# A change to a kernel

A Trainium2 kernel in raw Bass. Each change is traced through the code before it is run; then its result is given, and at the end why.

## The inputs

From the reference program:

~~~python
kernel_name = 'mk_audio_tower_d1_tok_audfeat256_r4_0cbbad'
~~~

The reference program's inputs, by name, type and shape:

~~~text
x: float32 [64, 1, 10240]
L0_tok_conv0_w: float32 [128, 1, 10]
L0_tok_conv0_b: float32 [128]
L0_tok_conv1_w: float32 [128, 128, 8]
L0_tok_conv1_b: float32 [128]
L0_tok_conv2_w: float32 [128, 128, 4]
L0_tok_conv2_b: float32 [128]
L0_tok_conv3_w: float32 [128, 128, 4]
L0_tok_conv3_b: float32 [128]
L0_tok_n0_w: float32 [128]
L0_tok_n0_b: float32 [128]
L0_tok_n1_w: float32 [128]
L0_tok_n1_b: float32 [128]
L0_tok_n2_w: float32 [128]
L0_tok_n2_b: float32 [128]
L0_tok_n3_w: float32 [128]
L0_tok_n3_b: float32 [128]
L0_tok_n4_w: float32 [128]
L0_tok_n4_b: float32 [128]
L0_tok_mlp_w1: float32 [128, 512]
L0_tok_mlp_b1: float32 [512]
L0_tok_mlp_w2: float32 [512, 512]
L0_tok_mlp_b2: float32 [512]
L0_tok_mlp_w3: float32 [512, 1]
L0_tok_mlp_b3: float32 [1]
L0_attn_wq: float32 [1024, 64]
L0_attn_wkv: float32 [128, 64]
L0_attn_wo: float32 [64, 1024]
L0_attn_q_norm_w: float32 [64]
L0_attn_k_norm_w: float32 [64]
L0_ffn_gamma: float32 [64]
L0_ffn_beta: float32 [64]
L0_ffn_Wr: float32 [64, 8]
L0_ffn_br: float32 [8]
L0_ffn_W1: float32 [8, 64, 128]
L0_ffn_b1: float32 [8, 128]
L0_ffn_W2: float32 [8, 128, 64]
L0_ffn_b2: float32 [8, 64]
~~~

## The kernel

This version passes the check below. Parts that the changes do not touch are left out, as marked.

~~~python
from contextlib import ExitStack, contextmanager
import numpy as np
import concourse.bass as bass
from concourse import mybir
F32 = mybir.dt.float32
BF16 = mybir.dt.bfloat16
F32R = mybir.dt.float32r
U32 = mybir.dt.uint32
ALU = mybir.AluOpType
ACT = mybir.ActivationFunctionType
AX_X = mybir.AxisListType.X
B = 64
L = 10240
C = 128
# ... lines 15 to 18 left out
NH, DH = 16, 64
# ... lines 20 to 22 left out
PAIRS = B // 2
QUADS = B // 4
# ... lines 25 to 49 left out
def audio_tower(nc, A, out):
    const_at, n_const = offsets(CONSTS)
    with ExitStack() as ctx:
        def sb(name, shape, dt=F32):
            return ctx.enter_context(nc.sbuf_tensor(name, shape, dt))
        def sem(name):
            return ctx.enter_context(nc.semaphore(name))
        ps = ctx.enter_context(nc.psum_tensor("ps", [128, 8, 512], F32))
        const = sb("const", [128, n_const])
        K = {name: const[:, a:a + n] for name, (a, n) in const_at.items()}
        par = sb("par", [128, len(PARAMS)])
        P_ = {name: par[:, n:n + 1] for n, name in enumerate(PARAMS)}
# ... lines 62 to 64 left out
        wqkv = sb("wqkv", [2 * DH, NH * DH + 2 * DH])
        wo = sb("wo", [128, NH // 2, DH])
# ... lines 67 to 84 left out
        epsc = sb("epsc", [128, 2])
# ... lines 86 to 88 left out
        cs = sb("cs", [128, 2, B])
        mv = sb("mv", [128, B, 2])
        rstd = sb("rstd", [128, B])
# ... lines 92 to 103 left out
        with nc.Block() as block:
            @block.sync
            def _(sp):
# ... lines 107 to 118 left out
                for j in range(TILES):
                    rows, groups = slice(j * SR, min((j + 1) * SR, GR)), slice(j * PER, min((j + 1) * PER, NG))
# ... lines 121 to 130 left out
            def _(ve):
                ve.memset(epsc[:, 0:1], EPS).then_inc(su_v, 1)
                ve.memset(epsc[:, 1:2], EPS_RMS).then_inc(su_v, 1)
                ve.wait_ge(ld_const, 64)
                ve.tensor_reduce(w0mean[:], w0[:], AX_X, ALU.add).then_inc(su_v, 1)
# ... lines 136 to 139 left out
                ve.tensor_tensor(w0[:], w0[:], w0mean[:].unsqueeze(2).to_broadcast([GR, NG + 1, C]),
                                 ALU.subtract).then_inc(su_v, 1)
                ve.tensor_copy(identb[:], K["ident"]).then_inc(su_v, 1)
                ve.tensor_copy(maskb[:], K["mask"].unsqueeze(1).to_broadcast([128, 4, 128])).then_inc(su_v, 1)
                ve.wait_ge(ld_conv, 16)
                ve.tensor_reduce(wmean[:], w123[:], AX_X, ALU.add).then_inc(su_v, 1)
# ... lines 146 to 148 left out
                ve.tensor_tensor(w123[:], w123[:], wmean[:].unsqueeze(2).to_broadcast([128, 16, C]),
# ... lines 150 to 159 left out
                ve.tensor_tensor(w0[:, 0:NG, :], w0[:, 0:NG, :], g0r[:].unsqueeze(1).to_broadcast([GR, NG, C]), ALU.mult
# ... lines 161 to 181 left out
        V = dict(ps=ps, K=K, P=P_, w0s=w0s, w123h=w123h, w123l=w123l, onesr=onesr,
                 gram=gram, bcen=bcen, epsc=epsc, mw1=mw1, mw2=mw2, mcol=mcol,
# ... lines 184 to 198 left out
        with ExitStack() as tok:
            V["h3"] = tok.enter_context(nc.sbuf_tensor("h3", [128, B * T3], F32))
            with phase_semaphores() as phase_sem:
                conv_phase(nc, A, V, phase_sem)
            V["h4"] = tok.enter_context(nc.sbuf_tensor("h4", [128, B, TN], F32))
# ... lines 204 to 207 left out
def conv_phase(nc, A, V, sem):
    ps, K, P_, epsc, bcen = V["ps"], V["K"], V["P"], V["epsc"], V["bcen"]
    w0s, w123h, w123l, onesr = (V[n] for n in ("w0s", "w123h", "w123l", "onesr"))
    gram, h3 = V["gram"], V["h3"]
    Y0, YA, YB, Y2, Y3, VB, XB = 0, 2, 3, 4, 5, 6, 7
    CHUNK = 2 * GC
    with ExitStack() as ctx:
        def sb(name, shape, dt=F32):
            return ctx.enter_context(nc.sbuf_tensor(name, shape, dt))
# ... lines 217 to 225 left out
        NORMS = ("1a", "1b", "2", "3")
        WIDTH = {"1a": T1, "1b": T1, "2": 2 * T2, "3": 2 * T3}
        BIAS = {"1a": 0, "1b": 0, "2": 1, "3": 2}
        Y = {s: ps[:, b, 0:WIDTH[s]] for s, b in (("1a", YA), ("1b", YB), ("2", Y2), ("3", Y3))}
        sq = {s: sb("sq" + s, [128, WIDTH[s]]) for s in NORMS}
        sqh = {s: sb("sqh" + s, [128, WIDTH[s]], F32R) for s in NORMS}
        sql = {s: sb("sql" + s, [128, WIDTH[s]], F32R) for s in NORMS}
        rs = sq
# ... lines 234 to 261 left out
        with nc.Block() as block:
            @block.sync
            def _(sp):
# ... lines 265 to 268 left out
                def stack(i):
# ... lines 270 to 274 left out
                    for j in range(TILES):
                        rows = slice(j * SR, min((j + 1) * SR, GR))
# ... lines 277 to 287 left out
            def _(pe):
# ... lines 289 to 293 left out
                def statu(i):
# ... lines 295 to 297 left out
                    pe.matmul(ps[0:GR, XB, :], gram[:], x8[:, i % 2, :], start=True, stop=True).then_inc(s_u, 1)
                def statv(i):
                    pe.wait_ge(s_gx, i + 1)
                    pe.matmul(ps[0:GR, XB, :], K["blkones"][0:GR, 0:GR], gx[:], start=True, stop=True
# ... lines 302 to 357 left out
            def _(ac):
# ... lines 359 to 371 left out
                def square(s):
                    def f(i):
# ... lines 374 to 376 left out
                        ac.activation(sq[s][:], Y[s], ACT.Square, bias=bcen[:, BIAS[s]:BIAS[s] + 1]
                                      ).then_inc(s_sq[s], 1)
                    return f
                def rsqrt(s):
                    def f(i):
                        ac.wait_ge(s_var[s], i + 1)
                        ac.activation(rs[s][:], ps[:, VB, 0:WIDTH[s]], ACT.Ln, bias=epsc[:, 0:1],
                                      scale=1.0 / (C - 1)).then_inc(s_ln[s], 1)
                        ac.wait_ge(s_ln[s], i + 1)
                        ac.activation(rs[s][:], rs[s][:], ACT.Exp, scale=-0.5).then_inc(s_rs[s], 1)
                    return f
                def rsqrt0(i):
# ... lines 389 to 391 left out
                    ac.activation(r0[:], ps[0:GR, XB, :], ACT.Ln, bias=K["eps0"][0:GR, :]).then_inc(s_ln0, 1)
                    ac.wait_ge(s_ln0, i + 1)
                    ac.activation(r0[:], r0[:], ACT.Exp, scale=-0.5).then_inc(s_r0, 1)
                def relu(s):
                    def f(i):
                        ac.wait_ge(s_yn[s], i + 1)
                        ac.activation(rs[s][:], rs[s][:], ACT.Relu, bias=P_["e" + s[0]], scale=P_["g" + s[0]]
                                      ).then_inc(s_act[s], 1)
                    return f
                def relu3(i):
                    ac.wait_ge(s_yn["3"], i + 1)
                    ac.activation(h3[:, i * 2 * T3:(i + 1) * 2 * T3], rs["3"][:], ACT.Relu, bias=P_["e3"],
                                  scale=P_["g3"]).then_inc(s_act["3"], 1)
# ... lines 405 to 410 left out
            def _(ve):
# ... lines 412 to 414 left out
                def product(i):
# ... lines 416 to 418 left out
                    ve.tensor_tensor(gx[:], ps[0:GR, XB, :], x8[:, i % 2, :], ALU.mult).then_inc(s_gx, 1)
# ... lines 420 to 438 left out
                def split_sq(s):
                    def f(i):
# ... lines 441 to 443 left out
                        high, low = split(ve, sqh[s][:], sql[s][:], sq[s][:])
# ... lines 445 to 454 left out
                def split_next(s):
                    def f(i):
# ... lines 457 to 459 left out
                        if s == "2":
# ... lines 461 to 463 left out
                            odd = [(oh[:, :, :, k], ol[:, :, :, k], x[:, :, :, 1 - k]) for k in range(2)]
                        else:
# ... lines 466 to 468 left out
                            odd = [(oh[:, :, k], ol[:, :, k], x[:, :, 1 - k]) for k in range(2)]
                        pairs = [split(ve, *o) for o in odd]
# ... lines 471 to 482 left out
            def _(po):
                def copy_edge(to, frm):
                    one = K["ones"][:, 0:1]
                    if len(frm.shape) > 2:
                        one = K["ones"][:, 0:2].unsqueeze(2)
# ... lines 488 to 514 left out
def importance_pool_phase(nc, V, sem):
    ps, K, P_, epsc = V["ps"], V["K"], V["P"], V["epsc"]
# ... lines 517 to 519 left out
    ZB, WB, IB, TB, PB = (0, 1), (2, 3), 4, 5, (6, 7)
# ... lines 521 to 525 left out
    at_m3 = {4 * i + 5: i for i in range(QUADS)}
# ... lines 527 to 537 left out
    SLOTS = range(-4, max(at_stat4) + 1)
    with ExitStack() as ctx:
        def sb(name, shape, dt=F32):
            return ctx.enter_context(nc.sbuf_tensor(name, shape, dt))
# ... lines 542 to 549 left out
        ex, imp, impn, rtot = (sb(n, [128, B]) for n in ("mex", "imp", "impn", "rtot"))
# ... lines 551 to 559 left out
        lrs = sb("plrs", [128, B])
        names = ("w", "xh", "xl", "l1", "z1", "zh", "zl", "l2", "z2", "acc", "m3", "ex", "imp", "tot", "cum", "cs",
                 "part", "wm", "turn", "hT", "pool", "st", "pm", "pl", "pr", "wx", "xt", "h4", "st4", "mv", "all")
        S = {n: sem("m_" + n) for n in names}
        with nc.Block() as block:
            @block.tensor
            def _(pe):
# ... lines 567 to 571 left out
                def layer1(i, m):
# ... lines 573 to 577 left out
                    at = slice(m * 128, (m + 1) * 128)
                    three_passes(pe, ps[:, ZB[m % 2], :], w1h[:, at], w1l[:, at], xh[:, i % 2, :], xl[:, i % 2, :],
                                 True, True).then_inc(S["l1"], 1)
                def layer2(i, m):
# ... lines 582 to 586 left out
                    at = slice(m * 128, (m + 1) * 128)
# ... lines 588 to 600 left out
                def totals(g):
                    a, b = GROUPS[g]
                    pe.wait_ge(S["imp"], 5 * g + 3)
                    pe.matmul(ps[:, IB, B:B + 4 * (b - a)], K["ones"], imp[:, 4 * a:4 * b], start=True, stop=True,
                              skip_group_check=True).then_inc(S["tot"], 1)
                def cumulate(g):
# ... lines 607 to 609 left out
                    pe.matmul(ps[:, IB, 2 * B:2 * B + n], K["stri"], impn[:, 4 * a:4 * b], start=True, stop=True,
                              skip_group_check=True)
                    pe.matmul(ps[:, IB, 2 * B + n:2 * B + 2 * n], K["tri"], impn[:, 4 * a:4 * b], start=True,
                              stop=True, skip_group_check=True).then_inc(S["cum"], 1)
                def turn(i):
                    turn_bank_free()
                    for r in range(4):
                        at = (4 * i + r) * T3
                        last = pe.transpose(ps[:, TB, r * C:(r + 1) * C], h3[:, at:at + T3], K["ident"])
# ... lines 619 to 633 left out
                def back(i):
                    turn_bank_free()
                    pe.wait_ge(S["wx"], i + 1)
                    for n in range(2):
                        last = pe.transpose(ps[:, TB, n * C:(n + 1) * C], wx[:, i % 2, n, :], K["ident"])
# ... lines 639 to 641 left out
                for s in SLOTS:
                    i, m = s // 4, s % 4
                    if i + 1 < QUADS:
                        layer1(i + 1, m)
                    if 0 <= i < QUADS:
# ... lines 647 to 660 left out
            def _(ac):
                def gelu1(i, m):
# ... lines 663 to 666 left out
                    ac.activation(z1f[:, m, :], ps[:, ZB[m % 2], :], ACT.Gelu, bias=mcol[:, m:m + 1]
                                  ).then_inc(S["z1"], 1)
                def gelu2(i, m):
# ... lines 670 to 673 left out
                    ac.activation(z2[:, m, :], ps[:, WB[m % 2], :], ACT.Gelu, bias=mcol[:, 4 + m:5 + m]
                                  ).then_inc(S["z2"], 1)
                def negative_exp(g):
                    a, b = GROUPS[g]
                    ac.wait_ge(S["m3"], b)
                    ac.activation(ex[:, 4 * a:4 * b], ps[:, IB, 4 * a:4 * b], ACT.Exp, bias=nb3[:], scale=-1.0
                                  ).then_inc(S["ex"], 1)
                def rsqrt(g):
                    a, b = GROUPS[g]
                    at = slice(2 * a, 2 * b)
                    ac.wait_ge(S["pm"], b)
                    ac.activation(pl[:, at], pm[:, at, 1], ACT.Ln, bias=epsc[:, 0:1], scale=float(C) / (C - 1)
                                  ).then_inc(S["pl"], 1)
                    ac.wait_ge(S["pl"], g + 1)
                    ac.activation(pr[:, at], pl[:, at], ACT.Exp, scale=-0.5).then_inc(S["pr"], 1)
                def keep_turned(i):
# ... lines 690 to 692 left out
                    ac.activation(hT[:, i % 2, :], ps[:, TB, :], ACT.Copy).then_inc(S["hT"], 1)
                def relu(i):
                    ac.wait_ge(S["xt"], i + 1)
                    ac.activation(h4[:, 4 * i:4 * i + 4, :], ps[:, TB, 0:2 * C].rearrange("p (r n) -> p r n", r=4),
                                  ACT.Relu, bias=P_["e4"], scale=P_["g4"]).then_inc(S["h4"], 1)
                ac.preload_act_table_set("gelu_and_others")
                for s in SLOTS:
                    i, m = s // 4, s % 4
                    if i + 1 < QUADS:
                        gelu1(i + 1, m)
                    if s in at_exp or s in at_norm:
# ... lines 704 to 708 left out
                        if i < QUADS:
# ... lines 710 to 714 left out
                    if 0 <= i < QUADS:
                        gelu2(i, m)
                ac.wait_ge(S["mv"], QUADS)
                ac.activation(lrs[:], mv[:, :, 1], ACT.Ln, bias=epsc[:, 0:1]).then_inc(S["all"], 1)
                ac.wait_ge(S["all"], 1)
                ac.activation(rstd[:], lrs[:], ACT.Exp, scale=-0.5).then_inc(S["all"], 1)
                ac.wait_ge(S["all"], 2)
            @block.vector
            def _(ve):
# ... lines 724 to 751 left out
                def sigmoid(g):
                    at = slice(4 * GROUPS[g][0], 4 * GROUPS[g][1])
                    ve.wait_ge(S["ex"], g + 1)
                    ve.tensor_scalar(ex[:, at], ex[:, at], 1.0, None, ALU.add).then_inc(S["imp"], 1)
                    ve.wait_ge(S["imp"], 5 * g + 1)
                    ve.reciprocal(impn[:, at], ex[:, at]).then_inc(S["imp"], 1)
                    ve.wait_ge(S["imp"], 5 * g + 2)
                    ve.tensor_scalar(imp[:, at], impn[:, at], EPS, None, ALU.add).then_inc(S["imp"], 1)
                def share(g):
                    a, b = GROUPS[g]
                    at = slice(4 * a, 4 * b)
                    ve.wait_ge(S["tot"], g + 1)
                    ve.reciprocal(rtot[:, at], ps[:, IB, B:B + 4 * (b - a)]).then_inc(S["imp"], 1)
# ... lines 765 to 767 left out
                def keep_sums(g):
# ... lines 769 to 771 left out
                    ve.tensor_copy(cs[:, :, 4 * a:4 * b], ps[:, IB, 2 * B:2 * B + 2 * n].rearrange(
# ... lines 773 to 818 left out
                for s in SLOTS:
                    i, m = s // 4, s % 4
                    if i + 1 < QUADS:
                        split_z(i + 1, m)
                    if m == 2 and 2 <= i + 2 < QUADS:
# ... lines 824 to 836 left out
                    if 0 <= i < QUADS:
                        weigh(i, m)
                ve.wait_ge(S["all"], 2)
            @block.gpsimd
            def _(po):
                for i in range(QUADS):
                    g, k = home[i]
                    po.wait_ge(S["cs"], g + 1)
                    if i >= 1:
                        po.wait_ge(S["wm"], i)
                    items = slice(4 * i, 4 * i + 4)
                    po.tensor_tensor(part[:], cs[:, :, items].unsqueeze(3).to_broadcast([128, 2, 4, TN]),
                                     K["iota"].unsqueeze(1).unsqueeze(1).to_broadcast([128, 2, 4, TN]),
                                     ALU.subtract).then_inc(S["part"], 1)
                    po.wait_ge(S["part"], 3 * i + 1)
                    po.tensor_scalar(part[:, :, :, 0:TN - 1], part[:, :, :, 0:TN - 1], 0.0, 1.0, ALU.max, ALU.min
                                     ).then_inc(S["part"], 1)
                    po.tensor_scalar(part[:, :, :, TN - 1:TN], part[:, :, :, TN - 1:TN], 0.0, None, ALU.max
                                     ).then_inc(S["part"], 1)
                    po.wait_ge(S["part"], 3 * i + 3)
                    if i >= 2:
                        po.wait_ge(S["pool"], i - 1)
                    po.tensor_tensor(wm[:, i % 2, :, :], part[:, 1, :, :], part[:, 0, :, :], ALU.subtract
                                     ).then_inc(S["wm"], 1)
def attention_phase(nc, V, sem):
    ps, K, epsc = V["ps"], V["K"], V["epsc"]
    h4, mv, rstd = V["h4"], V["mv"], V["rstd"]
    wqkv, wo, wqk, identb, maskb = V["wqkv"], V["wo"], V["wqk"], V["identb"], V["maskb"]
# ... lines 865 to 878 stand in the diff
    at_kadd = by_slot(QUADS, lambda q: first(q) + 3)
    at_ksq = by_slot(QUADS, lambda q: first(q) + 4)
    at_ksum = by_slot(QUADS, lambda q: first(q) + 5)
# ... lines 882 to 896 stand in the diff
        wh = sb("wh", [2 * DH, QK + 2 * DH], F32R)
        wl = sb("wl", [2 * DH, QK + 2 * DH], F32R)
        xc = sb("axc", [T, 4, DH])
        xf = sb("axf", [T, 4, DH])
        xn = sb("axn", [T, 2, 4, 2, DH], F32R)
        xT = sb("axT", [2 * DH, 2, NT], F32R)
        ka = sb("aka", [T, 4, DH])
        kb = sb("akb", [T, 4, DH])
        kr = sb("akr", [T, 4, DH])
        ks = sb("aks", [T, 4, DH])
        km = sb("akm", [T, 4, DH])
        kss, kln, rk = (sb(n, [T, 4]) for n in ("akss", "akln", "ark"))
        kn = sb("akn", [T, 4, 2, DH])
        kT = sb("akT", [2 * DH, 2, 4, 2, T])
        vs = sb("avs", [T, 2, 4, DH])
        t1 = sb("at1", [T, 2, 8 * DH])
        t2 = sb("at2", [T, 2, 8 * DH])
        qr = sb("aqr", [T, 2, 8 * DH])
# ... lines 915 to 924 stand in the diff
        pT = sb("apT", [T, NH, T])
        oT = V["h3"][:].rearrange("p (a h r t) -> p a h r t", a=2, h=HH, r=4)
        ysb = sb("aysb", [2 * DH, NT])
        yt = sb("ayt", [T, 4, DH])
# ... lines 929 to 935 stand in the diff
            @block.tensor
            def _(pe):
                readers = []
                def x_bank_free():
                    for name, n in readers:
                        pe.wait_ge(S[name], n)
                    readers.clear()
                def x_t(q):
                    x_bank_free()
                    pe.wait_ge(S["xn"], q + 1)
                    for r in range(4):
                        last = pe.transpose(ps[:, XB, r * T:(r + 1) * T],
                                            xn[:, q % 2, r, :, :].rearrange("p a d -> p (a d)").bitcast(F32), K["ident"])
                    last.then_inc(S["xt"], 1)
                    readers.append(("xa", q + 1))
                def k_v(q):
                    x_bank_free()
                    pe.wait_ge(S["xa"], q + 1)
                    for r in range(4):
                        x = xT[:, q % 2, r * T:(r + 1) * T]
                        out = ps[:, XB, r * 2 * DH:(r + 1) * 2 * DH]
                        pe.matmul(out, x, wh[:, QK:QK + 2 * DH], start=True, stop=False, skip_group_check=True)
                        last = pe.matmul(out, x, wl[:, QK:QK + 2 * DH], start=False, stop=True, skip_group_check=True)
                    last.then_inc(S["kv"], 1)
                    readers.append(("vs", q + 1))
                def k_t(q):
                    x_bank_free()
                    pe.wait_ge(S["kn"], q + 1)
                    for r in range(4):
                        last = pe.transpose(ps[:, XB, r * T:(r + 1) * T], kn[:, r, :, :].rearrange("p a d -> p (a d)"),
                                            K["ident"])
                    last.then_inc(S["kt"], 1)
                    readers.append(("kT", q + 1))
# ... lines 969 to 975 stand in the diff
                    pe.matmul(ps[:, QB[h], :], x, wh[:, h * 512:(h + 1) * 512], start=True, stop=False)
                    pe.matmul(ps[:, QB[h], :], x, wl[:, h * 512:(h + 1) * 512], start=False, stop=True
# ... lines 978 to 997 stand in the diff
                        last = pe.matmul(bank[:, p * 2 * T:(p + 1) * 2 * T], qT[:, i % 2, 2 * k + p, :],
                                         kT[:, i // 4 % 2, i % 4, :, :].rearrange("p a s -> p (a s)"), start=False,
                                         stop=True, skip_group_check=True)
                    last.then_inc(S["s"], 1)
                def p_t(n):
                    i, k = n // 4, n % 4
                    if n >= 1:
                        pe.wait_ge(S["pT"], n)
                    pe.wait_ge(S["pn"], n + 1)
                    for h in range(4):
                        last = pe.transpose(ps[:, TB, h * T:(h + 1) * T], pb[:, i % 2, 4 * k + h, :], K["ident"])
                    last.then_inc(S["pt"], 1)
                def p_v(m):
                    i, h = m // 2, m % 2
                    if m >= 1:
                        pe.wait_ge(S["oT"], m)
                    if i % 4 == 0 and h == 0:
                        pe.wait_ge(S["vs"], i // 4 + 1)
                    pe.wait_ge(S["pT"], 2 * m + 2)
                    for odd in range(2):
                        last = pe.matmul(ps[64 * odd:64 * odd + 64, OB, :], vs[:, i // 4 % 2, i % 4, :],
                                         pT[:, 8 * h + odd:8 * h + 8:2, :], start=True, stop=True)
                    last.then_inc(S["pv"], 1)
                def w_o(q, c):
                    if c == 0:
                        x_bank_free()
                        pe.wait_ge(S["oT"], 8 * q + 8)
                    for odd in range(2):
                        p = 2 * c + odd
                        last = pe.matmul(ps[64 * odd:64 * odd + 64, XB, :], wo[:, p, :],
                                         oT[:, q % 2, p, :, :].rearrange("p a t -> p (a t)"), start=(c == 0),
                                         stop=(c == 3), skip_group_check=True)
                    if c == 3:
                        last.then_inc(S["wo"], 1)
                        readers.append(("y", q + 1))
                def turn(q):
                    x_bank_free()
                    for r in range(4):
                        last = pe.transpose(ps[:, XB, r * T:(r + 1) * T], ysb[:, r * T:(r + 1) * T], K["ident"])
                    last.then_inc(S["tr"], 1)
                    readers.append(("res", q + 1))
                pe.wait_ge(S["set"], 3)
                for u in SLOTS:
                    if 0 <= u < PARTS:
                        scores(u)
                    if u in at_pt:
                        p_t(at_pt[u])
                    if u in at_q:
                        project(at_q[u])
                    if u in at_qt:
                        q_t(at_qt[u])
# ... lines 1049 to 1051 left out
                        k_v(at_kv[u])
                    if u in at_kt:
                        k_t(at_kt[u])
                    if u in at_wo:
                        w_o(*at_wo[u])
                    if u in at_tr:
                        turn(at_tr[u])
                    if u in at_pv:
                        p_v(at_pv[u])
            @block.vector
            def _(ve):
                def rope(out_a, out_b, x, n):
                    cos = K["ropec"].unsqueeze(1).to_broadcast([T, n, DH])
                    sin = K["ropes"].unsqueeze(1).to_broadcast([T, n, DH])
                    ve.tensor_tensor(out_a, x, cos, ALU.mult)
                    ve.tensor_tensor(out_b[:, :, 0:half], x[:, :, half:DH], sin[:, :, 0:half], ALU.mult)
                    return ve.tensor_tensor(out_b[:, :, half:DH], x[:, :, 0:half], sin[:, :, half:DH], ALU.mult)
                def rope_q(m):
                    i, h = m // 2, m % 2
                    ve.wait_ge(S["q"], m + 1)
                    if i >= 1:
                        ve.wait_ge(S["qr"], m - 1)
                    rope(t1[:, h, :].rearrange("p (h d) -> p h d", h=8), t2[:, h, :].rearrange("p (h d) -> p h d", h=8),
                         ps[:, QB[h], :].rearrange("p (h d) -> p h d", h=8), 8).then_inc(S["rope"], 1)
                def rope_k(q):
                    ve.wait_ge(S["kv"], q + 1)
                    if q >= 1:
                        ve.wait_ge(S["ka"], q)
                    kv = ps[:, XB, :].rearrange("p (r d) -> p r d", r=4)
                    rope(ka[:], kb[:], kv[:, :, 0:DH], 4).then_inc(S["kp"], 1)
                    if q >= 2:
                        ve.wait_ge(S["pv"], 8 * (q - 1))
                    ve.tensor_copy(vs[:, q % 2, :, :], kv[:, :, DH:2 * DH]).then_inc(S["vs"], 1)
                def sum_k(q):
                    ve.wait_ge(S["ks"], q + 1)
                    if q >= 1:
                        ve.wait_ge(S["kln"], q)
                    ve.tensor_reduce(kss[:], ks[:], AX_X, ALU.add).then_inc(S["kss"], 1)
# ... lines 1090 to 1112 stand in the diff
                    if n >= 8:
                        ve.wait_ge(S["pn"], n - 7)
                    ve.reciprocal(rc[:, i % 2, 4 * k:4 * k + 4], sm[:, i % 2, 4 * k:4 * k + 4]).then_inc(S["rc"], 1)
                def p_copy(n):
                    i, k = n // 4, n % 4
                    ve.wait_ge(S["pt"], n + 1)
                    if i >= 1:
                        ve.wait_ge(S["pv"], 2 * (i - 1) + k // 2 + 1)
                    ve.tensor_copy(pT[:, 4 * k:4 * k + 4, :], ps[:, TB, :].rearrange("p (h t) -> p h t", h=4)
                                   ).then_inc(S["pT"], 1)
                def residual(q):
                    h = h4[:, 4 * q:4 * q + 4, :]
                    ve.wait_ge(S["tr"], q + 1)
                    if q >= 1:
                        ve.wait_ge(S["res"], q)
                    turned = ps[:, XB, :].rearrange("p (r a d) -> p r a d", r=4, a=2)
                    ve.tensor_tensor(yt[:], turned[:, :, 0, :], h, ALU.add).then_inc(S["yt"], 1)
                    ve.wait_ge(S["yt"], q + 1)
                    ve.tensor_tensor(h, turned[:, :, 1, :], yt[:], ALU.add).then_inc(S["res"], 1)
                def statistics(q):
                    ve.wait_ge(S["res"], q + 1)
                    if q >= 1:
                        ve.wait_ge(S["mv"], q)
                    for r in range(4):
                        last = ve.bn_stats(st[:, r, :], h4[:, 4 * q + r, :])
                    last.then_inc(S["st"], 1)
                    ve.wait_ge(S["st"], q + 1)
# ... lines 1140 to 1148 left out
                for u in SLOTS:
# ... lines 1150 to 1155 left out
                    if u in at_q:
                        rope_q(at_q[u])
                    if u - 1 in at_q:
                        sum_q(at_q[u - 1])
# ... lines 1160 to 1163 left out
                    if u in at_tr:
                        residual(at_tr[u])
                    if u - 2 in at_tr:
                        statistics(at_tr[u - 2])
                ve.wait_ge(S["all"], 2)
            @block.scalar
            def _(ac):
                def keep_x(q):
                    ac.wait_ge(S["xt"], q + 1)
                    if q >= 2:
                        ac.wait_ge(S["q"], 8 * (q - 1))
                        ac.wait_ge(S["kv"], q - 1)
                    ac.activation(xT[:, q % 2, :], ps[:, XB, :], ACT.Copy).then_inc(S["xa"], 1)
                def rms_k(q):
                    ac.wait_ge(S["kss"], q + 1)
                    ac.activation(kln[:], kss[:], ACT.Ln, bias=epsc[:, 1:2], scale=1.0 / DH).then_inc(S["kln"], 1)
                    ac.wait_ge(S["kln"], q + 1)
                    if q >= 1:
                        ac.wait_ge(S["km"], q)
                    ac.activation(rk[:], kln[:], ACT.Exp, scale=-0.5).then_inc(S["rk"], 1)
                def keep_k(q):
                    ac.wait_ge(S["kt"], q + 1)
                    if q >= 2:
                        ac.wait_ge(S["s"], 16 * (q - 1))
                    for a in range(2):
                        rows = slice(a * DH, (a + 1) * DH)
                        last = ac.activation(kT[rows, q % 2, :, a, :],
                                             ps[rows, XB, :].rearrange("p (r s) -> p r s", r=4), ACT.Copy)
                    last.then_inc(S["kT"], 1)
                def square(m):
                    i, h = m // 2, m % 2
                    ac.wait_ge(S["rope"], m + 1)
# ... lines 1196 to 1226 stand in the diff
                    ac.wait_ge(S["pv"], m + 1)
                    if i >= 8 and i % 4 == 0 and h == 0:
                        ac.wait_ge(S["wo"], i // 4 - 1)
                    ac.activation(oT[:, i // 4 % 2, 4 * h:4 * h + 4, i % 4, :],
                                  ps[:, OB, :].rearrange("p (h t) -> p h t", h=4), ACT.Copy).then_inc(S["oT"], 1)
                def keep_y(q):
                    ac.wait_ge(S["wo"], q + 1)
                    if q >= 1:
                        ac.wait_ge(S["tr"], q)
                    ac.activation(ysb[:], ps[:, XB, :], ACT.Copy).then_inc(S["y"], 1)
                ac.preload_act_table_set("natural_log_exp_and_others")
                for u in SLOTS:
                    if u - 1 in at_pv:
                        keep_o(at_pv[u - 1])
                    if u - 1 in at_q:
                        square(at_q[u - 1])
                    if u - 1 in at_qt:
                        keep_q(at_qt[u - 1])
                    if u in at_rms:
                        rms_q(at_rms[u])
                    if u in at_xt:
                        keep_x(at_xt[u])
                    if u in at_krms:
                        rms_k(at_krms[u])
                    if u - 1 in at_kt:
                        keep_k(at_kt[u - 1])
                    if u - 1 in at_wo and at_wo[u - 1][1] == 3:
                        keep_y(at_wo[u - 1][0])
                    if 0 <= u < PARTS:
                        exps(u)
                ac.wait_ge(S["mv"], QUADS)
                ac.activation(lrs[:], mv[:, :, 1], ACT.Ln, bias=epsc[:, 0:1]).then_inc(S["all"], 1)
                ac.wait_ge(S["all"], 1)
                ac.activation(rstd[:], lrs[:], ACT.Exp, scale=-0.5).then_inc(S["all"], 1)
                ac.wait_ge(S["all"], 2)
            @block.gpsimd
            def _(po):
                def normal_x(q, n):
                    items = slice(4 * q, 4 * q + 4)
                    if n == 0:
                        if q >= 1:
                            po.wait_ge(S["xp"], 3 * q - 1)
                        po.tensor_tensor(xc[:], h4[:, items, :], mv[:, items, 0].unsqueeze(2).to_broadcast([T, 4, DH]),
                                         ALU.subtract).then_inc(S["xp"], 1)
                    elif n == 1:
# ... lines 1272 to 1274 left out
                        po.tensor_tensor(xf[:], xc[:], rstd[:, items].unsqueeze(2).to_broadcast([T, 4, DH]), ALU.mult
# ... lines 1276 to 1284 left out
                        low().then_inc(S["xn"], 1)
                def add_k(q):
                    po.wait_ge(S["kp"], q + 1)
                    if q >= 1:
                        po.wait_ge(S["km"], q)
                    po.tensor_tensor(kr[:], ka[:], kb[:], ALU.add).then_inc(S["ka"], 1)
                def square_k(q):
                    po.wait_ge(S["ka"], q + 1)
                    if q >= 1:
                        po.wait_ge(S["kss"], q)
                    po.tensor_tensor(ks[:], kr[:], kr[:], ALU.mult).then_inc(S["ks"], 1)
                def scale_k(q):
                    po.wait_ge(S["rk"], q + 1)
                    if q >= 1:
                        po.wait_ge(S["kn"], q)
                    po.tensor_tensor(km[:], kr[:], rk[:].unsqueeze(2).to_broadcast([T, 4, DH]), ALU.mult
                                     ).then_inc(S["km"], 1)
                def weigh_k(q):
                    po.wait_ge(S["km"], q + 1)
                    if q >= 1:
                        po.wait_ge(S["kt"], q)
                    po.tensor_tensor(kn[:], km[:].unsqueeze(2).to_broadcast([T, 4, 2, DH]),
                                     wqk[:].unsqueeze(1).unsqueeze(1).to_broadcast([T, 4, 2, DH]), ALU.mult
                                     ).then_inc(S["kn"], 1)
                def add_q(m):
                    i, h = m // 2, m % 2
                    po.wait_ge(S["rope"], m + 1)
# ... lines 1312 to 1317 stand in the diff
                    p = pb[:, i % 2, 4 * k:4 * k + 4, :]
                    po.tensor_tensor(p, p, rc[:, i % 2, 4 * k:4 * k + 4].unsqueeze(2).to_broadcast([T, 4, T]), ALU.mult
                                     ).then_inc(S["pn"], 1)
                for u in SLOTS:
                    if 0 <= u - 1 < PARTS:
# ... lines 1323 to 1328 stand in the diff
                        add_k(at_kadd[u])
                    if u in at_ksq:
                        square_k(at_ksq[u])
                    if u in at_kmul:
                        scale_k(at_kmul[u])
                    if u in at_kn:
                        weigh_k(at_kn[u])
def ffn_phase(nc, V, out, sem):
    ps, K, epsc = V["ps"], V["K"], V["epsc"]
    h4, mv, rstd = V["h4"], V["mv"], V["rstd"]
    fcol, fwr, fbr, fw1, fb1, fw2, fsel, fb2, fmask = (V[n] for n in (
        "fcol", "fwr", "fbr", "fw1", "fb1", "fw2", "fsel", "fb2", "fmask"))
    T, NT = C, 4 * C
    NP = E // 2
    SLOTS = NP * QUADS
    GI = 16
    GROUPS = B // GI
    U, G, YB, AB, LB, TB = (0, 1), (2, 3), 4, 5, 6, 7
    with ExitStack() as ctx:
        def sb(name, shape, dt=F32):
            return ctx.enter_context(nc.sbuf_tensor(name, shape, dt))
        w1s = sb("fw1s", [2 * DH, E, HID])
        w1h, w1l = (sb(n, [2 * DH, E, HID], F32R) for n in ("fw1h", "fw1l"))
        wrs = sb("fwrs", [2 * DH, E])
        wr2 = sb("fwr2", [2 * DH, 2 * E], F32R)
        betab = sb("fbetab", [DH, T])
        b1p = sb("fb1p", [HID, E])
# ... lines 1356 to 1359 left out
        rr = sb("frr", [T, B])
        rt = sb("frt", [T, B])
# ... lines 1362 to 1364 left out
        xa = sb("fxa", [2 * DH, QUADS, NT], F32R)
# ... lines 1366 to 1383 left out
        S = {n: sem("f_" + n) for n in names}
# ... lines 1385 to 1387 left out
        gate_t = {4 * q - 2: q for q in range(1, QUADS)}
        gating = {16 * (g - 1) + 7 + n: (g, n) for g in range(1, GROUPS) for n in range(7)}
        with nc.Block() as block:
            @block.tensor
            def _(pe):
# ... lines 1393 to 1440 left out
                def down(q, p):
# ... lines 1442 to 1446 left out
                    for odd in range(2):
                        e = 2 * p + odd
                        last = pe.matmul(ps[DH * odd:DH * odd + DH, YB, :], fw2[:, e, :], hw[:, e % 4, :],
                                         start=False, stop=(p == NP - 1), skip_group_check=True)
                    last.then_inc(S["down"], 1)
                def turn(q):
# ... lines 1453 to 1455 left out
                    for r in range(4):
                        last = pe.transpose(ps[:, TB, r * T:(r + 1) * T], ysb[:, q % 2, r * T:(r + 1) * T], K["ident"])
# ... lines 1458 to 1469 left out
                for s in range(SLOTS):
# ... lines 1471 to 1484 left out
                down(QUADS - 1, NP - 1)
                turn(QUADS - 1)
            @block.scalar
            def _(ac):
# ... lines 1489 to 1496 left out
                def gelu(q, e):
# ... lines 1498 to 1501 left out
                    ac.activation(hg[:, e % 4, :], ps[:, U[e % 2], :], ACT.Gelu, bias=b1p[:, e:e + 1]
# ... lines 1503 to 1508 left out
                def tanh(g):
                    ac.wait_ge(S["df"], g + 1)
                    ac.activation(th[:], df[:], ACT.Tanh, scale=0.5).then_inc(S["th"], 1)
                ac.preload_act_table_set("natural_log_exp_and_others")
                ac.wait_ge(S["r"], 2)
                ac.activation(rr[:], rt[:], ACT.Ln, bias=epsc[:, 0:1]).then_inc(S["r"], 1)
                ac.wait_ge(S["r"], 3)
                ac.activation(rr[:], rr[:], ACT.Exp, scale=-0.5).then_inc(S["r"], 1)
# ... lines 1517 to 1521 left out
                for s in range(SLOTS):
# ... lines 1523 to 1533 left out
                keep_y(QUADS - 1)
            @block.vector
            def _(ve):
# ... lines 1537 to 1542 left out
                riota = K["riota"].unsqueeze(1).to_broadcast([T, GI, E])
                def wide(x):
                    return x[:].unsqueeze(2).to_broadcast([T, GI, E])
                def gate_part(g, n):
                    if n == 0:
                        ve.wait_ge(S["lg"], 4 * (g + 1))
                        pair = ps[:, LB, 0:GI * 2 * E].rearrange("p (i e) -> p i e", i=GI)
                        step(ve.tensor_tensor(lga[:], pair[:, :, 0:E], brp[:].unsqueeze(1).to_broadcast([T, GI, E]),
# ... lines 1551 to 1554 left out
                    elif n == 1:
                        step(ve.tensor_reduce(m1[:], lg[:], AX_X, ALU.max))
# ... lines 1557 to 1561 left out
                    elif n == 2:
                        step(ve.tensor_reduce(i1[:], tg[:], AX_X, ALU.max))
# ... lines 1564 to 1569 left out
                    elif n == 3:
                        step(ve.tensor_reduce(m2[:], l2[:], AX_X, ALU.max))
# ... lines 1572 to 1579 left out
                    elif n == 4:
                        step(ve.tensor_reduce(i2[:], tg[:], AX_X, ALU.max))
# ... lines 1582 to 1584 left out
                    elif n == 5:
# ... lines 1586 to 1589 left out
                        step(ve.tensor_tensor(hot[:], hot[:], w12[:].unsqueeze(3).to_broadcast([T, 2, GI, E]), ALU.mult))
                        settled()
                    else:
# ... lines 1593 to 1598 left out
                        twice = wf[:].unsqueeze(2).to_broadcast([T, GI, 2, E])
# ... lines 1600 to 1611 left out
                def finish(q):
                    ve.wait_ge(S["ft"], q + 1)
                    turned = ps[:, TB, :].rearrange("p (r a d) -> p r a d", r=4, a=2)
# ... lines 1615 to 1619 left out
                ve.tensor_copy(betab[:], fcol[0:DH, 1:2].to_broadcast([DH, T])).then_inc(S["set"], 1)
# ... lines 1621 to 1649 left out
                for s in range(SLOTS):
# ... lines 1651 to 1657 left out
                finish(QUADS - 1)
            @block.gpsimd
            def _(po):
                po.memset(gst[:].rearrange("t i a e -> t (i a e)").bitcast(F32), 0.0).then_inc(S["gz"], 1)
                po.wait_ge(S["r"], 5)
                for q in range(QUADS):
# ... lines 1664 to 1667 left out
                    items = slice(4 * q, 4 * q + 4)
                    po.tensor_tensor(xc[:], h4[:, items, :], mv[:, items, 0].unsqueeze(2).to_broadcast([T, 4, DH]),
                                     ALU.subtract).then_inc(S["xp"], 1)
                    po.wait_ge(S["xp"], 3 * q + 1)
                    po.tensor_tensor(xn[:], xc[:], rr[:, items].unsqueeze(2).to_broadcast([T, 4, DH]), ALU.mult
# ... lines 1673 to 1679 left out
            def _(sp):
                for q in range(QUADS):
                    sp.wait_ge(S["fin"], q + 1)
                    sp.dma_start(out_v[:, 4 * q:4 * q + 4, :], yo[:, q % 2, :, :]).then_inc(stored[q % 2], 16)
                for s in stored:
                    sp.wait_ge(s, 16 * (QUADS // 2))
# ... lines 1686 to 1706 left out
def kernel(**inputs):
# ... lines 1708 to 1710 left out
    x = a["x"].reshape(B, L)
# ... lines 1712 to 1726 left out
    wq = a["attn_wq"].reshape(NH, DH, DH)[:, halves].reshape(NH * DH, DH)
    wkv = a["attn_wkv"]
    k, e, m = np.arange(128)[:, None, None], np.arange(E)[None, :, None], np.arange(HID)[None, None, :]
    arrays = {
# ... lines 1731 to 1741 left out
        "wo": a["attn_wo"].T.reshape(NH // 2, 2 * DH, DH).transpose(1, 0, 2),
# ... lines 1743 to 1759 left out
    out = nc.dram_tensor("out", (B, C, TN), F32, kind="ExternalOutput").ap()
# ... lines 1761 to 1763 left out
~~~

## The check

Each version is built for the chip and then run in the instruction-level simulator with its race detector on. The run must end, and the outputs must be finite and agree with the reference within bounds. A version can fail by a data race, a semaphore race, a deadlock, NaN or inf, wrong values, a read of memory that it has not written, or a refusal by the build. The simulator fills memory that was never written with NaN and refuses most reads of bytes that still belong to an earlier tile. The race detector takes semaphore waits and drains, with what follows from them, as order. Queue order serves between TensorE's matmuls and transposes, except in the row-tile case below; on another engine it does not order a compute instruction's write after an earlier compute instruction's read, whatever the distance. It also counts as data races, when nothing orders them, two engines on one PSUM bank and 32-partition quadrant, reads included; two matmuls from different row tiles of one tiling mode into one bank and quadrant; and two Pool instructions in which different Q7 cores both read or both write the same 16 partitions, the cores being counted from each operand's start partition. A wait on an engine's compute instruction covers its earlier compute instructions. Most reads of SBUF or PSUM bytes last written under another tensor's name are refused, padding included.

## Change 1, to the kernel above

~~~diff
--- before.py
+++ after.py
@@ -865,14 +865,14 @@
     T, QK, HH = C, NH * DH, NH // 2
     NT = 4 * T
     half = DH // 2
-    SB, QB, TB, OB, XB = (0, 1, 2), (3, 4), 5, 6, 7
+    SB, QB, QT, TB, OB, XB = (0, 1), (3, 4), 2, 5, 6, 7
     def first(q):
-        return 16 * (q - 1) if q else -14
+        return 16 * (q - 1)
     def by_slot(count, slot):
         return {slot(n): n for n in range(count)}
     PARTS = 4 * B
     HALVES = 2 * B
-    at_xn = {first(q) - 4 + n: (q, n) for q in range(QUADS) for n in range(4)}
+    at_xn = {first(q) - 6 + n: (q, n) for q in range(QUADS) for n in range(4)}
     at_xt = by_slot(QUADS, first)
     at_kv = by_slot(QUADS, lambda q: first(q) + 1)
     at_krope = by_slot(QUADS, lambda q: first(q) + 2)
@@ -882,15 +882,16 @@
     at_krms = by_slot(QUADS, lambda q: first(q) + 6)
     at_kmul = by_slot(QUADS, lambda q: first(q) + 7)
     at_kn = by_slot(QUADS, lambda q: first(q) + 8)
-    at_kt = by_slot(QUADS, lambda q: first(q) + 12)
-    at_q = by_slot(HALVES, lambda m: 4 * (m // 2) - 5 + 2 * (m % 2))
-    at_qt = by_slot(HALVES, lambda m: 4 * (m // 2) - 3 + 2 * (m % 2))
-    at_rms = by_slot(B, lambda i: 4 * i - 1)
+    at_kt = by_slot(QUADS, lambda q: first(q) + 13)
+    at_q = by_slot(HALVES, lambda m: 4 * (m // 2) - 9 + 2 * (m % 2))
+    at_rms = by_slot(HALVES, lambda m: 4 * (m // 2) - 7 + 2 * (m % 2))
+    at_qm = by_slot(HALVES, lambda m: 4 * (m // 2) - 6 + 2 * (m % 2))
+    at_qt = by_slot(HALVES, lambda m: 4 * (m // 2) - 5 + 2 * (m % 2))
     at_pt = by_slot(PARTS, lambda n: n + 3)
-    at_pv = by_slot(HALVES, lambda m: 4 * (m // 2) + 5 + 2 * (m % 2))
-    at_wo = {16 * (q + 1) + 5 + c: (q, c) for q in range(QUADS) for c in range(4)}
-    at_tr = by_slot(QUADS, lambda q: 16 * (q + 1) + 10)
-    SLOTS = range(first(0) - 4, max(at_tr) + 4)
+    at_pv = by_slot(HALVES, lambda m: 4 * (m // 2) + 6 + 2 * (m % 2))
+    at_wo = {16 * (q + 1) + 6 + c: (q, c) for q in range(QUADS) for c in range(4)}
+    at_tr = by_slot(QUADS, lambda q: 16 * (q + 1) + 11)
+    SLOTS = range(first(0) - 6, max(at_tr) + 4)
     with ExitStack() as ctx:
         def sb(name, shape, dt=F32):
             return ctx.enter_context(nc.sbuf_tensor(name, shape, dt))
@@ -915,10 +916,9 @@
         sqb = sb("asqb", [T, 2, 8 * DH])
         ssq = sb("assq", [T, NH])
         lrq = sb("alrq", [T, NH])
-        rq = sb("arq", [T, 2, NH])
+        rq = sb("arq", [T, NH])
         qT = sb("aqT", [2 * DH, 2, HH, T])
         mx = sb("amx", [T, 4, 4])
-        nb = sb("anb", [T, 4, 4])
         pb = sb("apb", [T, 2, NH, T])
         sm = sb("asm", [T, 2, NH])
         rc = sb("arc", [T, 2, NH])
@@ -929,7 +929,7 @@
         st = sb("ast", [T, 4, 6])
         lrs = sb("alrs", [T, B])
         names = ("set", "xp", "xn", "xt", "xa", "kv", "kp", "vs", "ka", "ks", "kss", "kln", "rk", "km", "kn", "kt", "kT",
-                 "q", "rope", "sq", "qr", "ssq", "lrq", "rq", "qt", "qT", "s", "mx", "nb", "ex", "rc", "pn", "pt", "pT",
+                 "q", "rope", "sq", "qr", "ssq", "lrq", "rq", "qm", "qt", "qT", "s", "mx", "ex", "rc", "pn", "pt", "pT",
                  "pv", "oT", "wo", "y", "tr", "yt", "res", "st", "mv", "all")
         S = {n: sem("a_" + n) for n in names}
         with nc.Block() as block:
@@ -969,7 +969,7 @@
                 def project(m):
                     i, h = m // 2, m % 2
                     if i >= 1:
-                        pe.wait_ge(S["qT"], m - 1)
+                        pe.wait_ge(S["sq"], m - 1)
                     if i % 4 == 0:
                         pe.wait_ge(S["xa"], i // 4 + 1)
                     x = xT[:, i // 4 % 2, (i % 4) * T:(i % 4 + 1) * T]
@@ -978,20 +978,21 @@
                               ).then_inc(S["q"], 1)
                 def q_t(m):
                     h = m % 2
-                    pe.wait_ge(S["sq"], m + 1)
-                    pe.wait_ge(S["qr"], m + 1)
+                    if m >= 1:
+                        pe.wait_ge(S["qT"], m)
+                    pe.wait_ge(S["qm"], m + 1)
                     for p in range(4):
-                        last = pe.transpose(ps[:, QB[h], p * T:(p + 1) * T], qr[:, h, p * 2 * DH:(p + 1) * 2 * DH],
+                        last = pe.transpose(ps[:, QT, p * T:(p + 1) * T], qr[:, h, p * 2 * DH:(p + 1) * 2 * DH],
                                             K["ident"])
                     last.then_inc(S["qt"], 1)
                 def scores(n):
                     i, k = n // 4, n % 4
-                    if n >= 3:
-                        pe.wait_ge(S["ex"], n - 2)
+                    if n >= 2:
+                        pe.wait_ge(S["ex"], n - 1)
                     if n % 16 == 0:
                         pe.wait_ge(S["kT"], i // 4 + 1)
                     pe.wait_ge(S["qT"], 2 * i + k // 2 + 1)
-                    bank = ps[:, SB[n % 3], :]
+                    bank = ps[:, SB[n % 2], :]
                     pe.matmul(bank, identb[:], maskb[:].rearrange("p a s -> p (a s)"), start=True, stop=False,
                               skip_group_check=True)
                     for p in range(2):
@@ -1090,23 +1091,16 @@
                 def sum_q(m):
                     i, h = m // 2, m % 2
                     ve.wait_ge(S["sq"], m + 1)
-                    if i >= 1 and h == 0:
-                        ve.wait_ge(S["lrq"], i)
+                    if i >= 1:
+                        ve.wait_ge(S["lrq"], m - 1)
                     ve.tensor_reduce(ssq[:, 8 * h:8 * h + 8], sqb[:, h, :].rearrange("p (h d) -> p h d", h=8), AX_X,
                                      ALU.add).then_inc(S["ssq"], 1)
                 def maximum(n):
-                    i, k = n // 4, n % 4
                     ve.wait_ge(S["s"], n + 1)
                     if n >= 4:
-                        ve.wait_ge(S["nb"], n - 3)
-                    ve.tensor_reduce(mx[:, k, :], ps[:, SB[n % 3], :].rearrange("p (h s) -> p h s", h=4), AX_X, ALU.max,
+                        ve.wait_ge(S["ex"], n - 3)
+                    ve.tensor_reduce(mx[:, n % 4, :], ps[:, SB[n % 2], :].rearrange("p (h s) -> p h s", h=4), AX_X, ALU.max,
                                      negate=True).then_inc(S["mx"], 1)
-                    ve.wait_ge(S["mx"], n + 1)
-                    ve.wait_ge(S["rq"], i + 1)
-                    if n >= 4:
-                        ve.wait_ge(S["ex"], n - 3)
-                    ve.tensor_tensor(nb[:, k, :], mx[:, k, :], rq[:, i % 2, 4 * k:4 * k + 4], ALU.mult
-                                     ).then_inc(S["nb"], 1)
                 def recip(n):
                     i, k = n // 4, n % 4
                     ve.wait_ge(S["ex"], n + 1)
@@ -1196,31 +1190,33 @@
                     if i >= 1:
                         ac.wait_ge(S["ssq"], m - 1)
                     ac.activation(sqb[:, h, :], ps[:, QB[h], :], ACT.Square).then_inc(S["sq"], 1)
-                def rms_q(i):
-                    ac.wait_ge(S["ssq"], 2 * i + 2)
-                    ac.activation(lrq[:], ssq[:], ACT.Ln, bias=epsc[:, 1:2], scale=1.0 / DH).then_inc(S["lrq"], 1)
-                    ac.wait_ge(S["lrq"], i + 1)
-                    if i >= 2:
-                        ac.wait_ge(S["nb"], 4 * (i - 1))
-                    ac.activation(rq[:, i % 2, :], lrq[:], ACT.Exp, scale=-0.5).then_inc(S["rq"], 1)
+                def rms_q(m):
+                    i, h = m // 2, m % 2
+                    heads = slice(8 * h, 8 * h + 8)
+                    ac.wait_ge(S["ssq"], m + 1)
+                    ac.activation(lrq[:, heads], ssq[:, heads], ACT.Ln, bias=epsc[:, 1:2], scale=1.0 / DH
+                                  ).then_inc(S["lrq"], 1)
+                    ac.wait_ge(S["lrq"], m + 1)
+                    if i >= 1:
+                        ac.wait_ge(S["qm"], m - 1)
+                    ac.activation(rq[:, heads], lrq[:, heads], ACT.Exp, scale=-0.5).then_inc(S["rq"], 1)
                 def keep_q(m):
                     i, h = m // 2, m % 2
                     ac.wait_ge(S["qt"], m + 1)
                     if i >= 2:
                         ac.wait_ge(S["s"], 4 * (i - 2) + 2 * h + 2)
-                    ac.activation(qT[:, i % 2, 4 * h:4 * h + 4, :], ps[:, QB[h], :].rearrange("p (h t) -> p h t", h=4),
+                    ac.activation(qT[:, i % 2, 4 * h:4 * h + 4, :], ps[:, QT, :].rearrange("p (h t) -> p h t", h=4),
                                   ACT.Copy).then_inc(S["qT"], 1)
                 def exps(n):
                     i, k = n // 4, n % 4
-                    ac.wait_ge(S["nb"], n + 1)
+                    ac.wait_ge(S["mx"], n + 1)
                     if n >= 8:
                         ac.wait_ge(S["pt"], n - 7)
                         ac.wait_ge(S["rc"], n - 7)
                     for h in range(4):
                         head = 4 * k + h
-                        last = ac.activation(pb[:, i % 2, head, :], ps[:, SB[n % 3], h * T:(h + 1) * T], ACT.Exp,
-                                             bias=nb[:, k, h:h + 1], scale=rq[:, i % 2, head:head + 1],
-                                             accum_out=sm[:, i % 2, head:head + 1])
+                        last = ac.activation(pb[:, i % 2, head, :], ps[:, SB[n % 2], h * T:(h + 1) * T], ACT.Exp,
+                                             bias=mx[:, k, h:h + 1], accum_out=sm[:, i % 2, head:head + 1])
                     last.then_inc(S["ex"], 1)
                 def keep_o(m):
                     i, h = m // 2, m % 2
@@ -1312,6 +1308,13 @@
                     if i >= 1:
                         po.wait_ge(S["qt"], m - 1)
                     po.tensor_tensor(qr[:, h, :], t1[:, h, :], t2[:, h, :], ALU.add).then_inc(S["qr"], 1)
+                def scale_q(m):
+                    h = m % 2
+                    po.wait_ge(S["rq"], m + 1)
+                    po.wait_ge(S["qr"], m + 1)
+                    q = qr[:, h, :].rearrange("p (h d) -> p h d", h=8)
+                    po.tensor_tensor(q, q, rq[:, 8 * h:8 * h + 8].unsqueeze(2).to_broadcast([T, 8, DH]), ALU.mult
+                                     ).then_inc(S["qm"], 1)
                 def normalize(n):
                     i, k = n // 4, n % 4
                     po.wait_ge(S["rc"], n + 1)
@@ -1323,6 +1326,8 @@
                         normalize(u - 1)
                     if u in at_q:
                         add_q(at_q[u])
+                    if u in at_qm:
+                        scale_q(at_qm[u])
                     if u in at_xn:
                         normal_x(*at_xn[u])
                     if u in at_kadd:
~~~

### Trace

1. The diff, hunk by hunk.
- Banks: `SB` becomes (0, 1), and bank 2 becomes `QT`. `first(0)` moves from -14 to -16 and `at_xn` starts at `first(q) - 6`.
- Slots: `at_kt` is `first + 13`. With i = m // 2 and h = m % 2, `at_q` is 4i-9+2h, `at_rms` (now per half) is 4i-7+2h, the new `at_qm` is 4i-6+2h, `at_qt` is 4i-5+2h and `at_pv` is 4i+6+2h. `at_wo` and `at_tr` come one slot later.
- `rq` shrinks to [T, NH]. `nb` and its semaphore go, and `qm` is added.
- `project` waits on `sq`. `q_t` waits on `qT` and `qm` and writes bank `QT`. `scores` uses `n % 2`.
- `sum_q` waits per half. `maximum` loses the multiply and its waits on `mx`, `rq` and `nb`.
- `rms_q` works per half, `keep_q` reads `QT`, and `exps` takes `bias=mx` with no scale.
- Pool gains `scale_q`, an in-place multiply of `qr[:, h, :]`.

2. Arithmetic. Before, the exponent was rq·s + rq·(−max s). Now q is scaled by `rq` before the transpose, so it is s' − max s' with s' = rq·s. Since rq > 0 these agree for unmasked entries. The mask term is no longer multiplied by rq. Its value is in lines left out. Head 8h+j of `qr[:, h, :]` meets column 8h+j of `rq`, the same layout that `sum_q` uses for `ssq`. `scale_q` has only SBUF fp32 operands starting at partition 0, the same form as `scale_k`, and is legal on Pool.

3. Banks `QB[h]`. `project(m)` overwrites what `rope_q(m-2)` and `square(m-2)` read. `pe.wait_ge(S["sq"], m - 1)` means `square(m-2)` has finished, and it ran after `ac.wait_ge(S["rope"], m + 1)`, so both readers are covered. For m=2, `sq`≥1 is `square(0)`. No transposes land in `QB` any more.

4. Bank `QT`. `q_t(m)` waits `qT`≥m, which is `keep_q(m-1)`, and `keep_q(m)` waits `qt`≥m+1. One writer and one reader alternate. `SB[n % 2]` never names bank 2.

5. Banks `SB`. `scores(n)` waits `ex`≥n-1, so `exps(n-2)` is done, and that waited `mx`≥n-1, which covers `maximum(n-2)`. `exps(n)` starts after `maximum(n)`, so ACT and DVE do not share the bank. `maximum(n)` writes `mx[:, n % 4]` after `ex`≥n-3, which is `exps(n-4)`, the last reader of that slot.

6. SBUF reuse.
- `qr[:, h]`: `add_q(m)` waits `qt`≥m-1, so `q_t(m-2)` is done, and it waited `qm`≥m-1. `scale_q(m)` waits `qr`≥m+1 for its same-engine read. `q_t(m)` waits `qm`≥m+1.
- `ssq`: `sum_q(m)` waits `lrq`≥m-1, the Ln of m-2, which read the same columns.
- `rq[:, heads]`: written after `qm`≥m-1, which is `scale_q(m-2)`.
- `lrq[:, heads]`: does the Ln of m overwrite what the Exp of m-2 read, with only queue order between them? The Ln waits `ssq`≥m+1, so it follows `sum_q(m)`, `square(m)` and `rope_q(m)`. `rope_q(m)` waits `qr`≥m-1, so it follows `add_q(m-2)`, `q_t(m-4)`, `scale_q(m-4)` and `rq`≥m-3. That reaches only the Exp of m-4.

7. Other orders for `lrq`. The Exp of m-2 increments `rq` to m-1. Its only waiter is `scale_q(m-2)`, so any chain passes through `qm`≥m-1 or a later Pool instruction. Take m=2, where the Ln sits at ACT slot -3 and the Exp of m=0 at slot -7.
- `scale_q(0)` is at slot -6 and `q_t(0)` at PE slot -5, waiting `qm`≥1.
- In the ACT loop, `keep_q(at_qt[u - 1])` precedes `rms_q(at_rms[u])`. `keep_q(0)` runs at slot -4 behind `ac.wait_ge(S["qt"], m + 1)`, which is `qt`≥1.
- ACT therefore passes a wait on `q_t(0)`, which followed `scale_q(0)`, which followed `rq`≥1, before it issues the Ln of m=2 at slot -3.
- In general `keep_q(m-2)` is at 4(i-1)-5+2h+1 = 4i-8+2h, one slot before `rms_q(m)` at 4i-7+2h. For m=127 that is slot 246 against 247.

This corrects the gap left in step 6: the `qt` wait in `keep_q` orders the rewrite of `lrq`.

8. Pool neighbours. `scale_q(m)` falls on even slots beside `normalize(u - 1)`, `normal_x` and the k steps. All printed operands span 128 partitions from 0, so each Q7 core keeps its own 16 partitions.

9. Deadlock in the q chain, with a = `at_q[m]`.
- PE `project`, DVE `rope_q` and Pool `add_q` run at a. ACT `square` and DVE `sum_q` run at a+1, `rms_q` at a+2, `scale_q` at a+3, `q_t` at a+4 and `keep_q` at a+5.
- `project(m)` needs `square(m-2)` at a-3. `rms_q(m)` needs `scale_q(m-2)` at a-1. `q_t(m)` needs `keep_q(m-1)` at a+3.
- `add_q(m)` needs `q_t(m-2)`, at the same slot a. On PE, `project(m)` comes before `q_t(m-2)`, which needs only `qT` and `qm` from earlier slots, so no cycle forms.
- `scores(4i)` needs `keep_q(2i)` at 4i-4, and `scores(4i+2)` needs `keep_q(2i+1)` at 4i-2.
- `keep_q(m)` waits `s`≥4(i-2)+2h+2, which is scores slot 4i-7+2h, before its own slot 4i-4+2h.
- `scores(n)` needs `exps(n-2)` at slot n-2. The DVE slot of `maximum` is in lines left out.

10. Bank `XB` timeline, with f = 16(q-1).
- `x_t(q)` is at f, `k_v` at f+1 and `k_t` at f+13. `w_o(q-2)` occupies f+6 to f+9 and `turn(q-2)` is at f+11.
- `w_o` frees the bank on `vs` (slot f+2) and waits `oT`≥8q'+8. For q'=0 that is `keep_o(7)`, with `p_v(7)` at 12+6+2 = 20, `keep_o` at 21 and `w_o` at 22.
- `keep_y` is at f+10 and `turn` waits `y` through `readers`. `k_t` at f+13 waits `res` from f+11. `keep_k` at f+14 precedes `x_t(q+1)` and `scores(16q)` at f+16.
- `rope_k(q)` at f+2 waits `pv`≥8(q-1), which is m = 8q-9 and i = 4q-5, at slot 16q-12 = f+4. That is two slots after f+2. In the old code it was slot f+3, also later, so the DVE position needs testing.

11. Testing that wait. Take q=2, so f=16, and `pv`≥8 means `p_v(7)`.
- The old code had `p_v(7)` at slot 19 against `at_krope` = 18. The new code has it at slot 20.
- DVE stalls inside `rope_k(2)` until `p_v(7)` finishes. The DVE call of `rope_k` is in lines left out (1160 to 1163), after `rope_q` and `sum_q` of its slot. PE and Pool place their k steps at `first + 1` and `first + 3`, so `at_krope` at `first + 2` = 18 fits.
- PE reaches `p_v` last in each slot, so it must clear slots 19 and 20. In the old code, slot 19 held `scores(19)`, `p_t(16)`, `project(12)` and `q_t`. These needed DVE work from slot 18 or earlier: `p_t(16)` needed `pT`≥16, with `p_copy(15)` at slot 18, and `scores(19)` needed `ex`≥17.
- In the new code, slot 20 holds `scores(20)`, which waits `ex`≥19, so `exps(18)` and `maximum(18)`. Scores were issued at 18, and the DVE slot is 18 or 19.
- Slot 20 also holds `p_t(17)`, which waits `pT`≥17, so `p_copy(16)`. That waits `pt`≥17, so `p_t(16)` at PE slot 19. `p_copy(16)` therefore belongs to DVE slot 19 or later, matching the old `p_v(7)` at 19 needing `p_copy(15)` after `p_t(15)` at 18.
- DVE sits in slot 18 at `ve.wait_ge(S["pv"], 8 * (q - 1))` and does not reach `p_copy(16)`. PE sits in `p_t(17)` at `pe.wait_ge(S["pT"], n)` and does not reach `p_v(7)`. The cycle closes.

12. Weighing. Steps 3 to 9 close, with `lrq` closed by the `qt` wait. Moving `at_pv` one slot later while `at_krope` stays puts `p_v(7)` behind `p_t(17)`, which needs a copy queued behind the blocked `rope_k(2)`. This holds on every schedule, given `rope_k` at slot f+2 and `p_copy(n)` no earlier than `p_t(n)`. The run is expected to hang at quad 2.

Verdict before the run: it deadlocks (chance of passing: 7 in 100).

### Result

The version deadlocked.

~~~text
DeadlockException: Deadlock detected!
simulate(): machine quiescent with 7 timeline(s) still parked — deadlock:
  Core 0: DVE waits for PE, PE waits for DVE.
  Core 0: DVE is stuck at I-17839 (TensorCopy, kernel.py:1085): a_pv (Sem234) is 7 and must be >= 8. PE I-12857 (Matmult, kernel.py:1019) would add 1, but comes 7 instructions after I-12849, where PE is stuck; 120 more instructions would add to it.
  Core 0: PE is stuck at I-12849 (EventSemaphore, just before kernel.py:1009): a_pT (Sem233) is 16 and must be >= 17. DVE I-17848 (TensorCopy, kernel.py:1115) would add 1, but comes 6 instructions after I-17839, where DVE is stuck; 239 more instructions would add to it.
  Core 0: PL is stuck at I-25151 (TensorTensor, kernel.py:1322): a_rc (Sem230) is 18 and must be >= 19. DVE I-17845 (Reciprocal, kernel.py:1109) would add 1, but comes 4 instructions after I-17839, where DVE is stuck; 237 more instructions would add to it.
  Core 0: SP is stuck at I-26622 (EventSemaphore): barrier_Pool_Activation_PE_DVE_SP_release (Sem97) is 0 and must be >= 1. PL I-26625 (EventSemaphore, just before kernel.py:198) would add 4, but comes 889 instructions after I-25151, where PL is stuck; 2 more instructions would add to it.
  Core 0: ACT is stuck at I-21584 (EventSemaphore, just before kernel.py:1218): a_mx (Sem228) is 19 and must be >= 20. DVE I-17842 (TensorReduce, kernel.py:1102) would add 1, but comes 2 instructions after I-17839, where DVE is stuck; 236 more instructions would add to it.
~~~

## Trying a fix

Step 11 found it: a_pv 7 of 8 is `rope_k(2)` at DVE slot 18 waiting for `p_v(7)`; a_pT 16 of 17 is PE in `p_t(17)`, slot 20. Restoring 5 in `at_pv` puts `p_v(7)` in slot 19, after `p_t(16)`.

~~~diff
--- before.py
+++ after.py
@@ -889,5 +889,5 @@
     at_qt = by_slot(HALVES, lambda m: 4 * (m // 2) - 5 + 2 * (m % 2))
     at_pt = by_slot(PARTS, lambda n: n + 3)
-    at_pv = by_slot(HALVES, lambda m: 4 * (m // 2) + 6 + 2 * (m % 2))
+    at_pv = by_slot(HALVES, lambda m: 4 * (m // 2) + 5 + 2 * (m % 2))
     at_wo = {16 * (q + 1) + 6 + c: (q, c) for q in range(QUADS) for c in range(4)}
     at_tr = by_slot(QUADS, lambda q: 16 * (q + 1) + 11)
~~~

At PE slot 19, `p_t(16)` needs `pT` 16, already reached, and `q_t(12)` needs `scale_q(12)` and `keep_q(11)`, both in slot 18. `p_v(7)` needs `keep_o(6)`, also in slot 18, so it can release `rope_k(2)`. The pattern repeats every 16 slots. `w_o` at 22 still follows `keep_o(7)` at 20. The remaining risk is a later fault in the left-out mask value or DVE loop, which the hang hid. Chance of passing: 89 in 100.

The patched version passed the check.

The run confirms the repair on the simulator; the patched version was not run on a chip. The patch cures the fault: `p_v(7)` no longer stands behind `p_t(17)`. It gives up only the extra slot for `p_v`; `w_o` and `turn` keep theirs, and the per-half scaling of q stays. `rope_k(2)` at slot 18 still waits for slot 19, so the margin stays thin. No other place needs mending.

## Why change 1 failed

The rule shows in the messages, which place each needed increment behind a stuck instruction: an engine passes nothing behind an unmet wait. Before the change the same wait stood, but `p_v(7)` sat in slot 19, ahead of `p_t(17)` and behind `p_t(16)`, which needs `p_copy(15)` and not `p_copy(16)`. The waits are unsatisfiable on any schedule, so a chip would hang too (not run); the Trainium skill's "Debugging Trainium Hangs" names such waits as a cause.

The trace in hindsight. Step 11 decided it and named the pair of waits. Two claims about `lrq` are false, without bearing on the verdict: step 6 says its chain reaches only the Exp of m-4, and step 7 says any chain must pass through `qm` or a later Pool instruction. A wait on an engine's compute instruction covers its earlier compute instructions, and the Ln of m follows `sum_q(m)`, which waits `sq` ≥ m+1 on `square(m)` at slot 4i-8+2h, later on ACT than the Exp of m-2 at 4i-11+2h. The rewrite was already ordered, and the `qt` chain of step 7 is a second valid order. Step 11 rested on left-out lines for the DVE slot of `rope_k` and its place before `p_copy(16)`; the message settles the place, with I-17848 behind I-17839, and its counts fit slot 18. Step 9 left the slot of `maximum` open: `a_mx` at 19 shows that `maximum(18)` ran before the stuck copy, and `maximum(19)` follows it. Step 2 left the mask value unseen. The patched version keeps the unscaled mask and the order of `lrq`, so both pass the simulator's check; on a chip, not run.

To carry over. When a change moves an instruction later in its engine's queue, take each wait that its increment must meet and check that nothing queued ahead of the instruction needs, directly or through other engines, anything queued behind that wait.
